# A change to a kernel

A Trainium2 kernel in Tile for eight cores. Each change is traced through the code before it is run; then its result is given, and at the end why.

## The inputs

From the reference program:

~~~python
kernel_name = 'mk_macaron_d2_jaxref_r8_5faf2a'
~~~

The reference program's inputs, by name, type and shape, before any split over the cores:

~~~text
L0_attn_x: bfloat16 [4, 512, 128]
L0_attn_W_DQ: bfloat16 [128, 32]
L0_attn_W_UQ: bfloat16 [32, 128]
L0_attn_W_QR: bfloat16 [32, 64]
L0_attn_W_DKV: bfloat16 [128, 32]
L0_attn_W_UK: bfloat16 [32, 128]
L0_attn_W_UV: bfloat16 [32, 128]
L0_attn_W_KR: bfloat16 [128, 4]
L0_attn_W_O: bfloat16 [128, 128]
L0_ffn_router_w: bfloat16 [128, 8]
L0_ffn_expert_bias: bfloat16 [8]
L0_ffn_w1: bfloat16 [8, 128, 128]
L0_ffn_w2: bfloat16 [8, 128, 128]
L0_ffn_w3: bfloat16 [8, 128, 128]
L0_ffn_sw1: bfloat16 [128, 128]
L0_ffn_sw2: bfloat16 [128, 128]
L0_ffn_sw3: bfloat16 [128, 128]
L1_attn_gate_W: bfloat16 [1152, 128]
L1_attn_value_W: bfloat16 [128, 128]
L1_attn_gamma: bfloat16 [128]
L1_attn_beta: bfloat16 [128]
L1_ffn_W_in: bfloat16 [2040, 128]
L1_ffn_b_in: bfloat16 [2040]
L1_ffn_W_out: bfloat16 [128, 2040]
~~~

## The kernel

This version passes the check below. Parts that the changes do not touch are left out, as marked.

~~~python
import numpy as np
import ml_dtypes
import concourse.bass as bass
from concourse import mybir
F32 = mybir.dt.float32
BF16 = mybir.dt.bfloat16
I32 = mybir.dt.int32
ALU = mybir.AluOpType
ACTF = mybir.ActivationFunctionType
AX = mybir.AxisListType
GROUPS = [list(range(8))]
SHIFTS = (0, -32, -16, -4, -1, 1, 4, 16, 32)
BIG = float(2 ** 20)
SCALE = float(1.0 / np.sqrt(np.float32(12.0)))
HALO = 32
LIM = 76.0 ** 2
def input_shard_spec():
    return {"L0_attn_x": (("core_a", "core_b"), None, None)}
def _tables():
    inv = 10000.0 ** (-np.arange(0, 4, 2, dtype=np.float64) / 4)
    pos = np.arange(512, dtype=np.float64)
    ang = pos[:, None] * inv
# ... lines 23 to 34 left out
    for order in ((3, 0, 2, 1), (2, 1, 0, 0)):
        q = np.concatenate([blk(tq, k) for k in order[:2]], 1)
        k_ = np.concatenate([blk(tk, k) for k in order], 1)
        rope.append(np.tile(np.concatenate([q, k_], 1), (4, 1)))
# ... lines 39 to 43 left out
    def anc(n):
        out = []
        while n > 0:
            p = (n - 1) // 2
            out.append((p, (n - 1) % 2))
            n = p
        return out
    for n in range(255):
        dst, col = (pa, n) if n < 127 else (pb, n - 127)
# ... lines 53 to 56 left out
        dst[127, col] = -BIG * ones
# ... lines 58 to 64 left out
    sel = np.stack([np.tile([1.0, 0.0], (128, 1)), np.tile([0.0, 1.0], (128, 1))])
    keep = np.tril(np.ones((128, 128)))
# ... lines 67 to 69 left out
        masks.append(np.concatenate([np.concatenate(r, 1) for r in lay], 1))
    amask = (np.stack(masks) - 1.0) * 1e30
    return const, rope, sel, amask
def kernel(tc, ins, outs):
# ... lines 74 to 81 left out
    pid = nc.partition_id()
    hid = pid % 2
    V, A, G, PE = nc.vector, nc.scalar, nc.gpsimd, nc.tensor
    def nosync(later, earlier):
        tc.add_manual_dep(
            later.ins, earlier.ins.name,
            mybir.DependencyInfo(mybir.DependencyClass.NoSync, mybir.DependencyReason.DATA),
            reason="psum group order",
        )
# ... lines 91 to 95 left out
    ):
        def wt(shape, dt, name):
            return wp.tile(shape, dt, name=name)
        def bank(shape, dt, name):
            return bp.tile(shape, dt, name=name, tag="bk")
        def st(shape, dt, name, bufs=4):
            return sp.tile(shape, dt, name=name, tag=name.split("@")[0], bufs=bufs)
        wz = wt([128, 512], BF16, "wz")
# ... lines 104 to 113 left out
        ident = const[:, 0:128]
# ... lines 115 to 125 left out
        w2 = wt([128, 9, 128], BF16, "w2")
        def wload(t, n, e0):
            nc.sync.dma_start(out=t[:, e0:e0 + 4, :], in_=ins["L0_ffn_w" + n][e0:e0 + 4, :, :].rearrange("e d h -> d e h"))
        wload(w1, "1", 0)
# ... lines 130 to 149 left out
        sel = wt([128, 2], F32, "sel")
# ... lines 151 to 170 left out
        gw = wt([128, 9, 128], BF16, "gw")
# ... lines 172 to 191 left out
        n_warm = [0]
        def warm(n, after=None):
            ps = bank([128, 512], F32, "warm%d" % n_warm[0])
            n_warm[0] += 1
            for _ in range(n):
                m = PE.matmul(ps[:], lhsT=wz[:, 0:128], rhs=wz[:], start=True, stop=True)
                if after is not None:
                    nosync(m, after)
        warm(8)
        last = {}
        def ln_stats(x, name):
            s6 = st([128, 6], F32, "s6@" + name)
            mv = st([128, 2], F32, "mv@" + name)
            rs = st([128, 1], F32, "rs@" + name)
            V.bn_stats(s6[:], x)
            V.bn_aggr(mv[:], s6[:])
            V.tensor_scalar(rs[:], mv[:, 1:2], 1e-5, None, op0=ALU.add)
            G.tensor_tensor(rs[:], rs[:], neghalf[:], op=ALU.pow)
            return mv, rs
        last = {}
        def dum(n, cols=256):
            ps = bank([128, 512], F32, "dum%d" % n_warm[0])
            n_warm[0] += 1
            for _ in range(n):
                PE.matmul(ps[:, 0:cols], lhsT=wz[:, 0:128], rhs=wz[:, 0:cols], start=True, stop=True)
        def ln_h(x, name, stats=None):
            mv, rs = stats or ln_stats(x, name)
            xm = st([128, 128], BF16, "xm@" + name)
            V.tensor_scalar(xm[:], x, mv[:, 0:1], None, op0=ALU.subtract)
            dg = st([128, 128], BF16, "dg@" + name)
            V.tensor_scalar(dg[:], ident, rs[:], None, op0=ALU.mult)
            return xm, dg
        def ln_t(xd, name, dst=None, rows=128):
            ps = bank([128, 128], F32, "hTp@" + name)
            PE.matmul(ps[0:rows, :], lhsT=xd[0][:, 0:rows], rhs=xd[1][:], start=True, stop=True)
            if dst is None:
                dst = st([128, 128], BF16, "hT@" + name)[:]
            last[name] = A.copy(dst[0:rows], ps[0:rows, :])
            return dst
        def ln_T(x, name, dst=None, prio=0, rows=128):
            with tc.high_priority(offset=prio):
                return ln_t(ln_h(x, name), name, dst, rows)
        def gating(lgp, name):
            mx = st([128, 2], F32, "mx@" + name)
            V.tensor_reduce(mx[:], lgp[:], axis=AX.X, op=ALU.max, negate=True)
            th = st([128, 2, 8], F32, "th@" + name)
            for t in range(2):
                A.activation(th[:, t, :], lgp[:, t, :], ACTF.Tanh, bias=mx[:, t:t + 1])
            om = st([128, 2, 8], F32, "om@" + name)
            V.tensor_scalar(om[:], th[:], -1.0, 1.0, op0=ALU.mult, op1=ALU.add)
            V.reciprocal(om[:], om[:])
            ex = st([128, 2, 8], F32, "ex@" + name)
            V.scalar_tensor_tensor(ex[:], th[:], 1.0, om[:], op0=ALU.add, op1=ALU.mult)
            sm = st([128, 2, 1], F32, "sm@" + name)
            V.tensor_reduce(sm[:, :, 0], ex[:], axis=AX.X, op=ALU.add)
            tb = st([128, 2, 8], F32, "tb@" + name)
            for t in range(2):
                V.scalar_tensor_tensor(tb[:, t, :], eb[:], sm[:, t, :], ex[:, t, :], op0=ALU.mult, op1=ALU.add)
            rv = st([128, 2, 1], F32, "rv@" + name)
            V.reciprocal(rv[:], sm[:])
            top = st([128, 2, 8], F32, "top@" + name)
            wg = st([128, 2, 8], BF16, "wg@" + name)
            for t in range(2):
                V.max(top[:, t, :], tb[:, t, :])
            sc = st([128, 2, 8], F32, "sc@" + name)
            V.tensor_tensor(sc[:], ex[:], rv[:].to_broadcast([128, 2, 8]), op=ALU.mult)
            for t in range(2):
                V.scalar_tensor_tensor(wg[:, t, :], tb[:, t, :], top[:, t, 1:2], sc[:, t, :], op0=ALU.is_ge, op1=ALU.mult)
            return [wg[:, t, :] for t in range(2)]
        PEM = {mybir.EngineType.PE}
        PVM = {mybir.EngineType.PE, mybir.EngineType.DVE}
        def acc(t, name):
            return ap.tile([128, 512], F32, name=name, tag="acc%d" % t)
        def keep(a, n, cols=256):
            for _ in range(n):
                PE.matmul(a[:, 512 - cols:512], lhsT=wz[:, 0:128], rhs=wz[:, 0:cols], start=False, stop=False, skip_group_check=True)
        def moe_pair(xs, hT2, name, xos, ln, order, k=0):
            hts = [hT2[:, 128 * t:128 * t + 128] for t in range(2)]
            xd = [ln_h(xs[t], "%s%d" % (ln, t)) for t in range(2)]
            wgs = []
            lgp = bank([128, 2, 8], F32, name + "_lg")
            for t in range(2):
                ln_t(xd[t], "%s%d" % (ln, t), hts[t])
                dum(2, 128)
            PE.matmul(lgp[:, 0, :], lhsT=hts[0], rhs=rwh[:], start=True, stop=True)
            y = [acc(t, "%s_y%d" % (name, t)) for t in range(2)]
            gg, sab = {}, {}
            def AB(t, e0):
                nm = "%s%d%d" % (name, t, e0)
                aps = bank([128, 4, 128], F32, nm + "a")
                bps = bank([128, 4, 128], F32, nm + "b")
                for j in range(4):
                    PE.matmul(aps[:, j, :], lhsT=w1[:, e0 + j, :], rhs=hts[t], start=True, stop=True)
                for j in range(4):
                    PE.matmul(bps[:, j, :], lhsT=w3[:, e0 + j, :], rhs=hts[t], start=True, stop=True)
                sa = st([128, 4, 128], BF16, "sa4@" + nm, 4)
                A.activation(sa[:], aps[:], ACTF.Silu)
                sab[t, e0] = sa, bps
            def GG(t, e0):
                sa, bps = sab[t, e0]
                g = st([128, 4, 128], BF16, "gg4@%s%d%d" % (name, t, e0), 4)
                V.tensor_tensor(g[:], sa[:], bps[:], op=ALU.mult)
                gg[t, e0] = g
            def E8():
                ab = bank([128, 2, 256], F32, name + "ab8")
                PE.matmul(ab[:, 0, :], lhsT=w1[:, 8, :], rhs=hT2[:, :], start=True, stop=True)
                PE.matmul(ab[:, 1, :], lhsT=w3[:, 8, :], rhs=hT2[:, :], start=True, stop=True)
                sa = st([128, 256], BF16, "sa8@" + name, 2)
                A.activation(sa[:], ab[:, 0, :], ACTF.Silu)
                g = st([128, 256], BF16, "gg8@" + name, 2)
                V.tensor_tensor(g[:], sa[:], ab[:, 1, :], op=ALU.mult)
                return g
            def RW(t, e0, E=V):
                nm = "%s%d%d" % (name, t, e0)
                rp = bank([128, 4, 128], F32, nm + "r")
                for j in range(4):
                    PE.matmul(rp[:, j, :], lhsT=wgs[t][:, e0 + j:e0 + j + 1].to_broadcast([128, 128]), rhs=ident, start=True, stop=True)
                R = st([128, 4, 128], BF16, "R@" + nm, 4)
                A.copy(R[:], rp[:])
                g = gg[t, e0]
                return E.tensor_tensor(g[:], g[:], R[:], op=ALU.mult)
            def Y(t, e0):
                for j in range(4):
                    PE.matmul(y[t][:, 0:128], lhsT=gg[t, e0][:, j, :], rhs=w2[:, e0 + j, :], start=False, stop=(e0 == 4 and j == 3), skip_group_check=True)
            AB(0, 0)
            PE.matmul(lgp[:, 1, :], lhsT=hts[1], rhs=rwh[:], start=True, stop=True)
            AB(*order[0])
            AB(*order[1])
            wgs.extend(gating(lgp, name))
            GG(0, 0)
            GG(*order[0])
            GG(*order[1])
            if name == "m1":
                AB(1, 4)
                GG(1, 4)
            RW(0, 0, G)
            last["rw"] = RW(0, 4, G)
            if name != "m1":
                AB(1, 4)
                GG(1, 4)
            g8 = E8()
            RW(1, 0)
# ... lines 334 to 338 left out
            Y(0, 4)
            V.scalar_tensor_tensor(xos[0], y[0][:, 0:128], 0.5, xs[0], op0=ALU.mult, op1=ALU.add)
            Y(1, 0)
            Y(1, 4)
            V.scalar_tensor_tensor(xos[1], y[1][:, 0:128], 0.5, xs[1], op0=ALU.mult, op1=ALU.add)
        def flat(a):
            return a.rearrange("p a d -> p (a d)")
        x0 = [flat(xall[:, bass.ds(3 - hid, 1), :]), flat(xall[:, bass.ds(hid, 1), :])]
        x1 = [wt([128, 128], F32, "x1_%d" % t) for t in range(2)]
        hT1 = wt([128, 256], BF16, "hT1")
        with tc.manual_schedule(engines=PVM):
            moe_pair(x0, hT1, "m1", [x1[t][:] for t in range(2)], "ln1", ((1, 0), (0, 4)), 3)
        nosync(G.tensor_copy(wuqp[:, :, 0:8], wuq[:].rearrange("p (h d) -> p h d", h=16)), last["rw"])
        qr_v = wqr[:].rearrange("p (h i e) -> p h i e", h=16, i=2)
        wq_v = wuqp[:, :, 8:24].rearrange("p h (i a e r) -> p h i a e r", i=2, a=2, e=2)
        for i in range(2):
            for r in range(2):
                nosync(G.tensor_copy(wq_v[:, :, i, :, :, r], qr_v[:, :, i, :].unsqueeze(2).to_broadcast([32, 16, 2, 2])), last["rw"])
        kr16 = wt([128, 2, 4, 2], BF16, "kr16")
        nosync(G.tensor_copy(kr16[:], wkr[:].rearrange("p (i e) -> p i e", i=2).unsqueeze(2).to_broadcast([128, 2, 4, 2])), last["rw"])
        G.tensor_copy(wk[:, :, 8:24], kr16[:].rearrange("p i m e -> p (i m e)").unsqueeze(1).to_broadcast([128, 16, 16]))
        nosync(G.memset(brow[0:8, 127:128], 1.0), last["rw"])
        wdT_ps = bank([32, 2, 128], BF16, "wdT_ps")
        PE.transpose(wdT_ps[:, 0, :], wdq[:], ident)
# ... lines 363 to 377 left out
        hT = wt([128, 256], BF16, "hTa")
        winT = wt([128, 2, 8, 128], BF16, "winT")
        woutT = wt([128, 2, 8, 128], BF16, "woutT")
        win2 = wt([128, 2, 8, 128], BF16, "win2")
        def wtr(kind, c, q, act=False):
            ps = bank([128, 4, 128], BF16, "wtr%s%d%d" % (kind, c, q))
            for p in range(4):
                o = 255 * (4 * q + p) + 127 * c
                PE.transpose(ps[:, p, :], win2[:, c, 4 * q + p, :] if kind == "i" else wout[:, o:o + 128], ident)
            (A.copy if act else V.tensor_copy)((winT if kind == "i" else woutT)[:, c, 4 * q:4 * q + 4], ps[:])
        def w2sub(c):
            for q in range(4):
                G.tensor_tensor(win2[:, c, 2 * q:2 * q + 2, 0:127], win[:, c, 2 * q:2 * q + 2, 0:127],
                                win[:, c, 2 * q:2 * q + 2, 127:128].to_broadcast([128, 2, 127]), op=ALU.subtract)
        QT = wt([128, 4, 256], BF16, "QT")
        QD = wt([128, 4, 128], BF16, "QD")
        KT = wt([128, 4, 256], BF16, "KT")
        KP = wt([128, 4, 256], BF16, "KP")
        hP = wt([128, 256], BF16, "hP")
        def proj(dst, col, w, src, tab, name):
            ps = bank([128, 4, 128], F32, name)
            for g in range(4):
                PE.matmul(ps[:, g, :], lhsT=w[:, 128 * g:128 * g + 128], rhs=src, start=True, stop=True)
            return V.tensor_tensor(dst[:, :, col:col + 128], ps[:], tab.unsqueeze(1).to_broadcast([128, 4, 128]), op=ALU.mult)
        def vproj(src, kb0, name):
            ps = bank([128, 2, 128], F32, name)
            for j in range(2):
                PE.matmul(ps[:, j, :], lhsT=src[:, 128 * j:128 * j + 128], rhs=wv[:], start=True, stop=True)
            V.tensor_copy(vext[:, kb0:kb0 + 2, :, 0:8], ps[:].rearrange("p j (h d) -> p j h d", h=16))
        o0t = acc(0, "oacc0")
        o0 = o0t[:, 0:144].rearrange("p (h c) -> p h c", h=16)
        o1 = ap.tile([128, 2, 16, 9], F32, name="oacc1", tag="acc1")
        def S(K, kc, Q, qc, half, name):
            pss = [bank([128, 4, 128], F32, name + "%d" % (2 * half + i)) for i in range(2)]
            for g in range(4):
                for i in range(2):
                    r = 2 * half + i
                    PE.matmul(pss[i][:, g, :],
                              lhsT=K[32 * r:32 * r + 32, g, kc:kc + 128],
                              rhs=Q[32 * r:32 * r + 32, g, qc:qc + 128], start=True, stop=True)
            pts = []
            for i in range(2):
                pt = st([128, 4, 128], BF16, "pt@" + name + "%d" % (2 * half + i), 10)
                e_ = A.activation(pt[:], pss[i][:], ACTF.Exp, scale=SCALE)
                if "exp" not in last:
                    nosync(e_, pl)
                last["exp"] = e_
                pts.append(pt)
            return pts
        def PV(pts, half, o, kb):
            for i in range(2):
                for g in range(4):
                    h = 4 * g + 2 * half + i
                    PE.matmul(o[:, h, :], lhsT=pts[i][:, g, :], rhs=vext[:, kb, h, :], start=False, stop=False, skip_group_check=True)
        sq = wt([128, 4, 768], BF16, "sq")
        nm = wt([128, 2, 16], BF16, "nm")
# ... lines 434 to 436 left out
        with tc.manual_schedule(engines={mybir.EngineType.PE, mybir.EngineType.DVE, mybir.EngineType.Pool}):
            def kp(t):
                proj(KT, 128 * t, wk_f, hT[:, 128 * t:128 * t + 128], rope[:, 256 + 128 * t:384 + 128 * t], "kp%d" % t)
            def qp(t):
                proj(QT, 128 * t, wq, hT[:, 128 * t:128 * t + 128], rope[:, 128 * t:128 * t + 128], "qp%d" % t)
            mv0, rs0 = ln_stats(x1[0][:], "ln20")
            mv1, rs1 = ln_stats(x1[1][:], "ln21")
            wtr("o", 0, 0, True)
            dum(3, 512)
            ln_t(ln_h(x1[0][:], "ln20", (mv0, rs0)), "ln20", hT[:, 0:128])
            wtr("o", 0, 1, True)
            kp(0)
            ln_t(ln_h(x1[1][:], "ln21", (mv1, rs1)), "ln21", hT[:, 128:256])
            qp(0)
            evs = [wt([128, 8, 128], BF16, "every%d" % t) for t in range(2)]
            with tc.collective(replica_groups=GROUPS, shared_outs=[e[:] for e in evs], sems=2) as cc:
                incs = [cc.remote_dma_broadcast_einops(evs[t][:], hT[:, 128 * t:128 * t + 128], remote_sem=cc.sems[t], repeat="R p f -> S p R f")
                        for t in range(2)]
                for t in range(2):
                    cc.wait_inc(cc.sems[t], incs[t], acquire=[evs[t][:]])
            pl = A.preload_act_table_set("exp_and_others")
            nosync(pl, last["ln21"])
            def mask(pts):
                for pt in pts:
                    V.tensor_tensor(pt[:], pt[:], tri.unsqueeze(1).to_broadcast([128, 4, 128]), op=ALU.mult)
            kp(1)
            ll0 = S(KT, 0, QT, 0, 0, "aLL")
            qp(1)
            ll1 = S(KT, 0, QT, 0, 1, "aLL")
            vproj(hT, 0, "vp")
            PE.matmul(o0t[:, 0:144], lhsT=zrow[:, 0:128], rhs=zrow[:, 0:144], start=True, stop=False, skip_group_check=True)
            PE.matmul(o1[:].rearrange("p a h c -> p (a h c)"), lhsT=zrow[:, 0:128], rhs=zrow[:], start=True, stop=False, skip_group_check=True)
            ls0 = S(KT, 128, QT, 0, 0, "aLs")
            mask(ll0)
            keep(o0t, 2)
            PV(ll0, 0, o0, 0)
            ls1 = S(KT, 128, QT, 0, 1, "aLs")
            mask(ll1)
            keep(o0t, 2)
            sh = (pid // 2) * 2 + 1 - hid
            ev = [e[:, bass.ds(sh, 1), :].rearrange("p a f -> p (a f)") for e in evs]
            es = wt([128, 2, 128], BF16, "es")
            G.tensor_copy(QD[:], QT[:, :, bass.ds(hid * 128, 128)])
            for g in range(4):
                G.tensor_tensor(sq[:, g, 0:256], QT[:, g, :], QT[:, g, :], op=ALU.mult)
            for g in range(4):
                G.tensor_tensor(sq[:, g, 256:512], KT[:, g, :], KT[:, g, :], op=ALU.mult)
            w2sub(0)
            w2sub(1)
            ss0 = S(KT, 128, QT, 128, 0, "ass")
            PV(ll1, 1, o0, 0)
            for t in range(2):
                V.tensor_copy(es[:, t, :], ev[t])
            V.tensor_copy(hP[:, 0:128], flat(es[:, bass.ds(hid, 1), :]))
            V.tensor_copy(hP[:, 128:256], es[:, 1, :])
            proj(KP, 0, wk_f, hP[:, 0:128], rope[:, 512:640], "kpp0")
            ss1 = S(KT, 128, QT, 128, 1, "ass")
            PV(ls0, 0, o0, 1)
            proj(KP, 128, wk_f, es[:, 1, :], rope[:, 640:768], "kpp1")
            mask(ss0)
            PV(ls1, 1, o0, 1)
            d0 = S(KP, 0, QD, 0, 0, "aD")
            keep(o0t, 1)
            PV(ss0, 0, o1[:, 0], 1)
            vproj(hP, 2, "vpp")
            mask(ss1)
            V.tensor_tensor(sq[:, :, 512:768], KP[:], KP[:], op=ALU.mult)
            d1 = S(KP, 0, QD, 0, 1, "aD")
            keep(o0t, 2)
            PV(ss1, 1, o1[:, 0], 1)
            lp0 = S(KP, 128, QT, 0, 0, "aLp")
            keep(o0t, 2)
            PV(d0, 0, o1[:, 1], 2)
            nps = bank([128, 6, 4, 4], F32, "nps")
            for k in range(6):
                for g in range(4):
                    PE.matmul(nps[:, k, g, :], lhsT=sq[:, g, 128 * k:128 * k + 128], rhs=bo, start=True, stop=True)
            V.tensor_reduce(nm[:, 0, :], nps[:, 0:2].rearrange("p k g r -> p (g r) k"), axis=AX.X, op=ALU.max)
            V.tensor_reduce(nm[:, 1, :], nps[:, 2:6].rearrange("p k g r -> p (g r) k"), axis=AX.X, op=ALU.max)
            lp1 = S(KP, 128, QT, 0, 1, "aLp")
            PV(d1, 1, o1[:, 1], 2)
            nT = bank([16, 2, 128], BF16, "nT")
            for k in range(2):
                PE.transpose(nT[:, k, :], nm[:, k, :], ident)
            V.tensor_reduce(hm[:], nT[:], axis=AX.X, op=ALU.max)
            V.tensor_tensor(hm[:, 0:1], hm[:, 0:1], hm[:, 1:2], op=ALU.mult)
            V.tensor_scalar(okf[:], hm[:, 0:1], LIM, None, op0=ALU.is_le)
            PV(lp0, 0, o0, 3)
            cps = bank([1, 1], F32, "cps")
            PE.matmul(cps[:], lhsT=okf[:], rhs=onec[0:16, :], start=True, stop=True)
            V.tensor_copy(cnt[:], cps[:])
            PV(lp1, 1, o0, 3)
        flag = nc.values_load(cnt[0:1, 0:1], min_val=0, max_val=16)
        on = wt([128, 2, 128], BF16, "on")
        osb = [st([128, 16, 9], F32, "osb@%d" % t, 2) for t in range(2)]
        for t in (1, 0):
            V.tensor_scalar(osb[t][:], o1[:, 1], sel[:, t:t + 1], None, op0=ALU.mult)
        for t in (1, 0):
            ot = o0 if t == 0 else o1[:, 0]
            tot = st([128, 16, 9], F32, "tot@%d" % t, 2)
            V.tensor_tensor(tot[:], osb[t][:], ot, op=ALU.add)
            rc = st([128, 16, 1], F32, "rc@%d" % t)
            V.reciprocal(rc[:], tot[:, :, 8:9])
            V.tensor_tensor(on[:, t, :].rearrange("p (h d) -> p h d", h=16), tot[:, :, 0:8],
                            rc[:].to_broadcast([128, 16, 8]), op=ALU.mult)
        with tc.If(flag < 16, preferred_fallthrough_block=False):
            am = wt([128, 2, 512], BF16, "am")
            nc.sync.dma_start(out=am[:], in_=amask_d[:, :, :].rearrange("h p c -> (h p) c")[bass.ds(hid * 128, 128), :].rearrange("p (t c) -> p t c", t=2))
            QTf = QT[:].rearrange("p g c -> p (g c)")
            KTf = KT[:].rearrange("p g c -> p (g c)")
            KPf = KP[:].rearrange("p g c -> p (g c)")
            vf = vext[:].rearrange("p k h c -> p k (h c)")
            with tc.For_i(0, 4, 1) as gi:
# ... lines 550 to 557 left out
                for t in range(2):
                    for r in range(4):
# ... lines 560 to 572 left out
                        for k in range(4):
                            PE.transpose(tp[:, k, :], fp[:, 128 * k:128 * k + 128], ident)
                        fpT = st([128, 4, 128], BF16, "fpT@" + nmn, 2)
                        V.tensor_copy(fpT[:], tp[:])
                        fo = bank([128, 8], F32, "fo" + nmn)
                        for k in range(4):
                            PE.matmul(fo[:], lhsT=fpT[:, k, :], rhs=vc[:, k, 9 * r:9 * r + 8], start=(k == 0), stop=(k == 3))
                        V.tensor_scalar(oc[:, t, 8 * r:8 * r + 8], fo[:], fm[:, 1:2], None, op0=ALU.mult)
                V.tensor_copy(on[:, :, bass.ds(gi * 32, 32)], oc[:])
        x2 = wt([128, 2, 128], F32, "x2")
        gwT = wt([128, 9, 128], BF16, "gwT")
        vwT = wt([128, 128], BF16, "vwT")
        with tc.manual_schedule(engines={mybir.EngineType.PE, mybir.EngineType.Activation}):
# ... lines 586 to 588 left out
            bps_ = bank([128, 16], BF16, "bT_ps")
            b_ = PE.transpose(bps_[:], brow[:], ident[0:16, 0:16])
            A.copy(win2[:, :, :, 127], bps_[:].rearrange("p (c k) -> p c k", c=2))
            wtr("o", 1, 0, True)
            wtr("o", 1, 1, True)
            dum(1, 256)
            for t in (1, 0):
                tp_ = PE.transpose(oT_ps[:, t, :], on[:, t, :], ident)
            V.tensor_copy(oT[:], oT_ps[:].rearrange("p t c -> p (t c)"))
            wtr("i", 0, 0, True)
            for t in (1, 0):
                PE.matmul(pr[:, t, :], lhsT=oT[:, 128 * t:128 * t + 128], rhs=wo[:], start=True, stop=True)
            nosync(A.preload_act_table_set("silu_and_others"), tp_)
            for t in (1, 0):
                for u_ in range(2):
                    slot = hid if t == u_ else 1 - hid
                    r_ = slice(64 * u_, 64 * u_ + 64)
                    V.tensor_tensor(flat(x2[:][r_, bass.ds(slot, 1), :]), pr[r_, t, :], x1[t][r_, :], op=ALU.add)
            wtr("i", 0, 1, True)
            wtr("i", 1, 0, True)
            wtr("i", 1, 1, True)
            x3 = [wt([128, 128], F32, "x3_%d" % t) for t in range(2)]
            hT3 = wt([128, 256], BF16, "hT3")
        with tc.manual_schedule(engines=PVM):
            moe_pair([x2[:, t, :] for t in range(2)], hT3, "m2", [x3[t][:] for t in range(2)], "ln3", ((0, 4), (1, 0)), 2)
        def fff_pair(xs, name, hs, outs_, k0, stats=None):
            y = [acc(t, "%s_y%d" % (name, t)) for t in range(2)]
            hts, lg, act = {}, {}, {}
            def L(t, q, c):
                p = bank([128, 4, 128], F32, "%s%d%d%d" % (name, t, q, c))
                first = None
                for j in range(4):
                    m = PE.matmul(p[:, j, :], lhsT=winT[:, c, 4 * q + j, :], rhs=hts[t], start=(j == 0), stop=False, skip_group_check=True)
                    if first is None:
                        first = m
                    else:
                        nosync(m, first)
                lg[t, q, c] = p
            def D(t, q):
                dec = st([128, 4, 128], BF16, "dec@%s%d%d" % (name, t, q), 4)
                V.tensor_scalar(dec[:], lg[t, q, 0][:], 0.0, None, op0=ALU.is_gt)
                act[t, q] = st([128, 2, 4, 128], BF16, "act@%s%d%d" % (name, t, q), 4)
                return dec
            def P(t, q, c, dec):
                PE.matmul(lg[t, q, c][:], lhsT=(pathA, pathB)[c], rhs=dec[:], start=False, stop=True, skip_group_check=True)
                A.activation(act[t, q][:, c], lg[t, q, c][:], ACTF.Silu)
            def Y(t, q, c):
                for j in range(4):
                    PE.matmul(y[t][:, 0:128], lhsT=act[t, q][:, c, j, :], rhs=woutT[:, c, 4 * q + j, :],
                              start=(q == 0 and j == 0 and c == 0), stop=(q == 1 and j == 3 and c == 1), skip_group_check=True)
            def res(t):
                with tc.high_priority(offset=60):
                    V.scalar_tensor_tensor(outs_[t], y[t][:, 0:128], 0.5, xs[t], op0=ALU.mult, op1=ALU.add)
# ... lines 642 to 682 left out
        x4 = [wt([128, 128], F32, "x4_%d" % t) for t in range(2)]
        with tc.manual_schedule(engines=PEM):
            ps = bank([128, 4, 128], BF16, "gwTp1")
            for n in range(4):
                PE.transpose(ps[:, n, :], gw[:, 4 + n, :], ident)
            A.copy(gwT[:, 4:8], ps[:])
            ps = bank([128, 4, 128], BF16, "gwTp0")
            for n in range(4):
                PE.transpose(ps[:, n, :], gw[:, n, :], ident)
            A.copy(gwT[:, 0:4], ps[:])
            ps = bank([128, 2, 128], BF16, "gvTp")
            PE.transpose(ps[:, 0, :], gw[:, 8, :], ident)
            PE.transpose(ps[:, 1, :], vw[:], ident)
            A.copy(gwT[:, 8, :], ps[:, 0, :])
            A.copy(vwT[:], ps[:, 1, :])
            fff_pair([x3[t][:] for t in range(2)], "f1", hF[0:2], [x4[t][:] for t in range(2)], 3)
        vx = wt([128, 256 + 2 * HALO], BF16, "vx")
        edge = wt([128, 2 * HALO], BF16, "edge")
        edges = wt([128, 8, 2 * HALO], BF16, "edges")
        ORDER = (1, 2, 3, 4, 5, 6, 7, 8)
        ths = []
        xb4 = []
        x5 = [wt([128, 128], F32, "x5_%d" % t) for t in range(2)]
        o = [acc(t, "go%d" % t) for t in range(2)]
        pgs = [wt([128, 9, 128], BF16, "pg%d" % t) for t in range(2)]
        base = [HALO, HALO + 128]
        hop = [192, -64]
        def vtok(t, s_):
            v0 = vx[:, base[t] + s_:base[t] + s_ + 64]
            return bass.AP(tensor=v0.tensor, offset=v0.offset, ap=[list(v0.ap[0]), [hop[t], 2], [1, 64]])
        def vsum(t):
            PE.matmul(o[t][:, 0:128], lhsT=wz[:, 0:128], rhs=wz[:, 0:128], start=True, stop=False, skip_group_check=True)
            for n in range(9):
                for c in range(2):
                    c0 = base[t] + SHIFTS[n] + c * hop[t]
                    PE.matmul(o[t][64 * c:64 * c + 64, 0:128], lhsT=vx[:, c0:c0 + 64], rhs=halfI, start=False, stop=False, skip_group_check=True)
        def prod(t, n0):
            v0 = vx[:, base[t] + SHIFTS[n0]:base[t] + SHIFTS[n0] + 64]
            v2 = bass.AP(tensor=v0.tensor, offset=v0.offset, ap=[list(v0.ap[0]), [SHIFTS[n0 + 1] - SHIFTS[n0], 2], [hop[t], 2], [1, 64]])
            sl = slice(n0 - 1, n0 + 1)
            V.tensor_tensor(pgs[t][:, sl, :].rearrange("p s (c k) -> p s c k", c=2),
                            ths[t][:, sl, :].rearrange("p s (c k) -> p s c k", c=2), v2, op=ALU.mult)
        def psum(t, slots, last_=False):
            for i in slots:
                PE.matmul(o[t][:, 0:128], lhsT=pgs[t][:, i, :], rhs=halfI, start=False, stop=(last_ and i == slots[-1]), skip_group_check=True)
        def two(a):
            return a.rearrange("p (c k) -> p c k", c=2)
        hts = []
        def vproj5(t, hT):
            vps = bank([128, 128], F32, "vps%d" % t)
            PE.matmul(vps[:], lhsT=vwT[:], rhs=hT, start=True, stop=True)
            return vps
        def gates(t):
            hT = hts[t]
            th = wt([128, 9, 128], BF16, "gth%d" % t)
            ths.append(th)
            for q in range(2):
                gp = bank([128, 4, 128], F32, "gp%d%d" % (t, q))
                for j in range(4):
                    PE.matmul(gp[:, j, :], lhsT=gwT[:, ORDER[4 * q + j], :], rhs=hT, start=True, stop=True)
                A.activation(th[:, 4 * q:4 * q + 4, :], gp[:], ACTF.Tanh, scale=0.5)
            gp = bank([128, 128], F32, "gp%d2" % t)
            PE.matmul(gp[:], lhsT=gwT[:, 0, :], rhs=hT, start=True, stop=True)
            A.activation(th[:, 8, :], gp[:], ACTF.Tanh, scale=0.5)
            xb = wt([128, 128], F32, "xb4_%d" % t)
            G.tensor_tensor(xb[:], x4[t][:], bet[:], op=ALU.add)
            xb4.append(xb)
        def mid(t):
            V.tensor_tensor(two(pgs[t][:, 8, :]), two(ths[t][:, 8, :]), vtok(t, 0), op=ALU.mult)
        with tc.manual_schedule(engines=PVM):
# ... lines 753 to 758 left out
            vps = vproj5(0, hts[0])
            V.tensor_copy(edge[:, 0:HALO], vps[:, 0:HALO])
            V.tensor_copy(edge[:, HALO:2 * HALO], vps[:, 128 - HALO:128])
            V.tensor_copy(vtok(0, 0), two(vps[:]))
            with tc.collective(replica_groups=GROUPS, shared_outs=[edges[:]], sems=1) as cc:
                (recv,) = cc.sems
                inc = cc.remote_dma_broadcast_einops(edges[:], edge[:], remote_sem=recv, repeat="R p f -> S p R f")
                cc.wait_inc(recv, inc, acquire=[edges[:]])
            gates(0)
            dg1 = st([128, 128], BF16, "dg@ln51")
            V.tensor_scalar(dg1[:], ident, st1[1][:], None, op0=ALU.mult)
            dum(1, 256)
            hts.append(ln_t((xm1, dg1), "ln51"))
            dum(2, 128)
            vps = vproj5(1, hts[1])
            V.tensor_copy(vtok(1, 0), two(vps[:]))
            gates(1)
            mid(0)
            vsum(1)
            for n in (1, 3, 5, 7):
                prod(1, n)
            mid(1)
            ex_ = edges[:, bass.ds((pid // 2) * 2 + 1 - hid, 1), :].rearrange("p a f -> p (a f)")
            V.tensor_copy(vx[:, 0:HALO], ex_[:, HALO:2 * HALO])
            V.tensor_copy(vx[:, HALO + 256:2 * HALO + 256], ex_[:, 0:HALO])
            for n in (1, 3, 5, 7):
                prod(0, n)
            psum(1, tuple(range(9)), True)
            dum(1, 256)
            vsum(0)
            psum(0, (8, 0, 1, 2, 3, 4, 5, 6, 7), True)
            dum(8, 512)
            def sx(x, nm_):
                s6 = st([128, 6], F32, "s6@" + nm_)
                V.bn_stats(s6[:], x)
                return s6
            def ag(s6, nm_):
                mv = st([128, 2], F32, "mv@" + nm_)
                V.bn_aggr(mv[:], s6[:])
                return mv
            def rsq(mv, nm_):
                rs = st([128, 1], F32, "rs@" + nm_)
                V.tensor_scalar(rs[:], mv[:, 1:2], 1e-5, None, op0=ALU.add)
                G.tensor_tensor(rs[:], rs[:], neghalf[:], op=ALU.pow)
                return rs
            us = [st([128, 128], F32, "u@%d" % t, 2) for t in range(2)]
            def mku(t, mv):
                V.scalar_tensor_tensor(us[t][:], o[t][:, 0:128], mv[:, 0:1], gam[:], op0=ALU.subtract, op1=ALU.mult)
            def mkx(t, rs):
                V.scalar_tensor_tensor(x5[t][:], us[t][:], rs[:], xb4[t][:], op0=ALU.mult, op1=ALU.add)
            def mkm(t, mv):
                xm = st([128, 128], BF16, "xm@f2n%d" % t)
                V.tensor_scalar(xm[:], x5[t][:], mv[:, 0:1], None, op0=ALU.subtract)
                return xm
            def mkd(t, rs):
                dg = st([128, 128], BF16, "dg@f2n%d" % t)
                V.tensor_scalar(dg[:], ident, rs[:], None, op0=ALU.mult)
                return dg
            a1 = sx(o[1][:, 0:128], "lng1")
            m1_ = ag(a1, "lng1")
            a0 = sx(o[0][:, 0:128], "lng0")
            r1 = rsq(m1_, "lng1")
            m0 = ag(a0, "lng0")
            mku(1, m1_)
            r0 = rsq(m0, "lng0")
            mkx(1, r1)
            a1 = sx(x5[1][:], "f2n1")
            mku(0, m0)
            f1_ = ag(a1, "f2n1")
            mkx(0, r0)
            r1 = rsq(f1_, "f2n1")
            a0 = sx(x5[0][:], "f2n0")
            xm1 = mkm(1, f1_)
            f0 = ag(a0, "f2n0")
            dg1 = mkd(1, r1)
            r0 = rsq(f0, "f2n0")
            xm0 = mkm(0, f0)
            dg0 = mkd(0, r0)
        ress = [wt([128, 128], BF16, "res%d" % t) for t in range(2)]
        with tc.manual_schedule(engines=PEM):
# ... lines 839 to 860 left out
~~~

## The check

Each version is built for the chip and then run in the instruction-level simulator with its race detector on. The run must end, and the outputs must be finite and agree with the reference within bounds. A version can fail by a data race, a semaphore race, a deadlock, NaN or inf, wrong values, a read of memory that it has not written, or a refusal by the build. The simulator fills memory that was never written with NaN and refuses most reads of bytes that still belong to an earlier tile. Tile gives a tile its slot at its first write; tiles of one tag take their slots in the order in which the code first writes them, while other ready work may be reordered; a deadlock over slots is found when the kernel is built.

## Change 1, to the kernel above

~~~diff
--- before.py
+++ after.py
@@ -214,29 +214,33 @@
             n_warm[0] += 1
             for _ in range(n):
                 PE.matmul(ps[:, 0:cols], lhsT=wz[:, 0:128], rhs=wz[:, 0:cols], start=True, stop=True)
-        def ln_h(x, name, stats=None):
-            mv, rs = stats or ln_stats(x, name)
+        def ln_x(x, mv, name):
             xm = st([128, 128], BF16, "xm@" + name)
             V.tensor_scalar(xm[:], x, mv[:, 0:1], None, op0=ALU.subtract)
+            return xm
+        def ln_h(x, name, stats=None, xm=None):
+            mv, rs = stats or ln_stats(x, name)
+            xm = xm or ln_x(x, mv, name)
             dg = st([128, 128], BF16, "dg@" + name)
             V.tensor_scalar(dg[:], ident, rs[:], None, op0=ALU.mult)
             return xm, dg
-        def ln_t(xd, name, dst=None, rows=128):
+        def ln_t(xd, name, dst=None, rows=128, dve=False):
             ps = bank([128, 128], F32, "hTp@" + name)
             PE.matmul(ps[0:rows, :], lhsT=xd[0][:, 0:rows], rhs=xd[1][:], start=True, stop=True)
             if dst is None:
                 dst = st([128, 128], BF16, "hT@" + name)[:]
-            last[name] = A.copy(dst[0:rows], ps[0:rows, :])
+            last[name] = (V.tensor_copy if dve else A.copy)(dst[0:rows], ps[0:rows, :])
             return dst
         def ln_T(x, name, dst=None, prio=0, rows=128):
             with tc.high_priority(offset=prio):
                 return ln_t(ln_h(x, name), name, dst, rows)
-        def gating(lgp, name):
+        def gating(lgp, name, filler):
             mx = st([128, 2], F32, "mx@" + name)
             V.tensor_reduce(mx[:], lgp[:], axis=AX.X, op=ALU.max, negate=True)
             th = st([128, 2, 8], F32, "th@" + name)
             for t in range(2):
                 A.activation(th[:, t, :], lgp[:, t, :], ACTF.Tanh, bias=mx[:, t:t + 1])
+            filler()
             om = st([128, 2, 8], F32, "om@" + name)
             V.tensor_scalar(om[:], th[:], -1.0, 1.0, op0=ALU.mult, op1=ALU.add)
             V.reciprocal(om[:], om[:])
@@ -260,6 +264,7 @@
             return [wg[:, t, :] for t in range(2)]
         PEM = {mybir.EngineType.PE}
         PVM = {mybir.EngineType.PE, mybir.EngineType.DVE}
+        PVA = {mybir.EngineType.PE, mybir.EngineType.DVE, mybir.EngineType.Activation}
         def acc(t, name):
             return ap.tile([128, 512], F32, name=name, tag="acc%d" % t)
         def keep(a, n, cols=256):
@@ -267,7 +272,9 @@
                 PE.matmul(a[:, 512 - cols:512], lhsT=wz[:, 0:128], rhs=wz[:, 0:cols], start=False, stop=False, skip_group_check=True)
         def moe_pair(xs, hT2, name, xos, ln, order, k=0):
             hts = [hT2[:, 128 * t:128 * t + 128] for t in range(2)]
-            xd = [ln_h(xs[t], "%s%d" % (ln, t)) for t in range(2)]
+            sts = [ln_stats(xs[t], "%s%d" % (ln, t)) for t in range(2)]
+            xms = [ln_x(xs[t], sts[t][0], "%s%d" % (ln, t)) for t in range(2)]
+            xd = [ln_h(xs[t], "%s%d" % (ln, t), sts[t], xms[t]) for t in range(2)]
             wgs = []
             lgp = bank([128, 2, 8], F32, name + "_lg")
             for t in range(2):
@@ -312,13 +319,12 @@
                 return E.tensor_tensor(g[:], g[:], R[:], op=ALU.mult)
             def Y(t, e0):
                 for j in range(4):
-                    PE.matmul(y[t][:, 0:128], lhsT=gg[t, e0][:, j, :], rhs=w2[:, e0 + j, :], start=False, stop=(e0 == 4 and j == 3), skip_group_check=True)
+                    last["y"] = PE.matmul(y[t][:, 0:128], lhsT=gg[t, e0][:, j, :], rhs=w2[:, e0 + j, :], start=False, stop=(e0 == 4 and j == 3), skip_group_check=True)
             AB(0, 0)
             PE.matmul(lgp[:, 1, :], lhsT=hts[1], rhs=rwh[:], start=True, stop=True)
+            wgs.extend(gating(lgp, name, lambda: GG(0, 0)))
             AB(*order[0])
             AB(*order[1])
-            wgs.extend(gating(lgp, name))
-            GG(0, 0)
             GG(*order[0])
             GG(*order[1])
             if name == "m1":
@@ -346,7 +352,7 @@
         x0 = [flat(xall[:, bass.ds(3 - hid, 1), :]), flat(xall[:, bass.ds(hid, 1), :])]
         x1 = [wt([128, 128], F32, "x1_%d" % t) for t in range(2)]
         hT1 = wt([128, 256], BF16, "hT1")
-        with tc.manual_schedule(engines=PVM):
+        with tc.manual_schedule(engines=PVA):
             moe_pair(x0, hT1, "m1", [x1[t][:] for t in range(2)], "ln1", ((1, 0), (0, 4)), 3)
         nosync(G.tensor_copy(wuqp[:, :, 0:8], wuq[:].rearrange("p (h d) -> p h d", h=16)), last["rw"])
         qr_v = wqr[:].rearrange("p (h i e) -> p h i e", h=16, i=2)
@@ -439,14 +445,18 @@
                 proj(KT, 128 * t, wk_f, hT[:, 128 * t:128 * t + 128], rope[:, 256 + 128 * t:384 + 128 * t], "kp%d" % t)
             def qp(t):
                 proj(QT, 128 * t, wq, hT[:, 128 * t:128 * t + 128], rope[:, 128 * t:128 * t + 128], "qp%d" % t)
-            mv0, rs0 = ln_stats(x1[0][:], "ln20")
-            mv1, rs1 = ln_stats(x1[1][:], "ln21")
+            st0 = ln_stats(x1[0][:], "ln20")
+            st1 = ln_stats(x1[1][:], "ln21")
+            xd0 = ln_x(x1[0][:], st0[0], "ln20")
+            xd1 = ln_x(x1[1][:], st1[0], "ln21")
             wtr("o", 0, 0, True)
-            dum(3, 512)
-            ln_t(ln_h(x1[0][:], "ln20", (mv0, rs0)), "ln20", hT[:, 0:128])
-            wtr("o", 0, 1, True)
+            xd0 = ln_h(x1[0][:], "ln20", st0, xd0)
+            ln_t(xd0, "ln20", hT[:, 0:128])
+            xd1 = ln_h(x1[1][:], "ln21", st1, xd1)
+            dum(2, 128)
+            ln_t(xd1, "ln21", hT[:, 128:256])
             kp(0)
-            ln_t(ln_h(x1[1][:], "ln21", (mv1, rs1)), "ln21", hT[:, 128:256])
+            dum(1, 512)
             qp(0)
             evs = [wt([128, 8, 128], BF16, "every%d" % t) for t in range(2)]
             with tc.collective(replica_groups=GROUPS, shared_outs=[e[:] for e in evs], sems=2) as cc:
@@ -460,19 +470,22 @@
                 for pt in pts:
                     V.tensor_tensor(pt[:], pt[:], tri.unsqueeze(1).to_broadcast([128, 4, 128]), op=ALU.mult)
             kp(1)
+            dum(2, 512)
             ll0 = S(KT, 0, QT, 0, 0, "aLL")
             qp(1)
+            dum(1, 256)
             ll1 = S(KT, 0, QT, 0, 1, "aLL")
             vproj(hT, 0, "vp")
             PE.matmul(o0t[:, 0:144], lhsT=zrow[:, 0:128], rhs=zrow[:, 0:144], start=True, stop=False, skip_group_check=True)
             PE.matmul(o1[:].rearrange("p a h c -> p (a h c)"), lhsT=zrow[:, 0:128], rhs=zrow[:], start=True, stop=False, skip_group_check=True)
+            wtr("o", 0, 1)
             ls0 = S(KT, 128, QT, 0, 0, "aLs")
             mask(ll0)
-            keep(o0t, 2)
+            keep(o0t, 3)
             PV(ll0, 0, o0, 0)
             ls1 = S(KT, 128, QT, 0, 1, "aLs")
             mask(ll1)
-            keep(o0t, 2)
+            keep(o0t, 3)
             sh = (pid // 2) * 2 + 1 - hid
             ev = [e[:, bass.ds(sh, 1), :].rearrange("p a f -> p (a f)") for e in evs]
             es = wt([128, 2, 128], BF16, "es")
@@ -490,47 +503,49 @@
             V.tensor_copy(hP[:, 0:128], flat(es[:, bass.ds(hid, 1), :]))
             V.tensor_copy(hP[:, 128:256], es[:, 1, :])
             proj(KP, 0, wk_f, hP[:, 0:128], rope[:, 512:640], "kpp0")
+            keep(o0t, 1)
             ss1 = S(KT, 128, QT, 128, 1, "ass")
             PV(ls0, 0, o0, 1)
+            mask(ss0)
+            keep(o0t, 2)
+            d0 = S(KP, 0, QD, 0, 0, "aD")
+            PV(ls1, 1, o0, 1)
             proj(KP, 128, wk_f, es[:, 1, :], rope[:, 640:768], "kpp1")
-            mask(ss0)
-            PV(ls1, 1, o0, 1)
-            d0 = S(KP, 0, QD, 0, 0, "aD")
             keep(o0t, 1)
+            mask(ss1)
+            d1 = S(KP, 0, QD, 0, 1, "aD")
             PV(ss0, 0, o1[:, 0], 1)
             vproj(hP, 2, "vpp")
-            mask(ss1)
             V.tensor_tensor(sq[:, :, 512:768], KP[:], KP[:], op=ALU.mult)
-            d1 = S(KP, 0, QD, 0, 1, "aD")
             keep(o0t, 2)
+            lp0 = S(KP, 128, QT, 0, 0, "aLp")
             PV(ss1, 1, o1[:, 0], 1)
-            lp0 = S(KP, 128, QT, 0, 0, "aLp")
-            keep(o0t, 2)
-            PV(d0, 0, o1[:, 1], 2)
             nps = bank([128, 6, 4, 4], F32, "nps")
             for k in range(6):
                 for g in range(4):
                     PE.matmul(nps[:, k, g, :], lhsT=sq[:, g, 128 * k:128 * k + 128], rhs=bo, start=True, stop=True)
             V.tensor_reduce(nm[:, 0, :], nps[:, 0:2].rearrange("p k g r -> p (g r) k"), axis=AX.X, op=ALU.max)
             V.tensor_reduce(nm[:, 1, :], nps[:, 2:6].rearrange("p k g r -> p (g r) k"), axis=AX.X, op=ALU.max)
+            PV(d0, 0, o1[:, 1], 2)
             lp1 = S(KP, 128, QT, 0, 1, "aLp")
-            PV(d1, 1, o1[:, 1], 2)
             nT = bank([16, 2, 128], BF16, "nT")
             for k in range(2):
                 PE.transpose(nT[:, k, :], nm[:, k, :], ident)
             V.tensor_reduce(hm[:], nT[:], axis=AX.X, op=ALU.max)
             V.tensor_tensor(hm[:, 0:1], hm[:, 0:1], hm[:, 1:2], op=ALU.mult)
             V.tensor_scalar(okf[:], hm[:, 0:1], LIM, None, op0=ALU.is_le)
-            PV(lp0, 0, o0, 3)
+            PV(d1, 1, o1[:, 1], 2)
             cps = bank([1, 1], F32, "cps")
             PE.matmul(cps[:], lhsT=okf[:], rhs=onec[0:16, :], start=True, stop=True)
             V.tensor_copy(cnt[:], cps[:])
+            PV(lp0, 0, o0, 3)
+            osb = [st([128, 16, 9], F32, "osb@%d" % t, 2) for t in range(2)]
+            for t in (1, 0):
+                V.tensor_scalar(osb[t][:], o1[:, 1], sel[:, t:t + 1], None, op0=ALU.mult)
             PV(lp1, 1, o0, 3)
+        nosync(A.preload_act_table_set("silu_and_others"), last["exp"])
         flag = nc.values_load(cnt[0:1, 0:1], min_val=0, max_val=16)
         on = wt([128, 2, 128], BF16, "on")
-        osb = [st([128, 16, 9], F32, "osb@%d" % t, 2) for t in range(2)]
-        for t in (1, 0):
-            V.tensor_scalar(osb[t][:], o1[:, 1], sel[:, t:t + 1], None, op0=ALU.mult)
         for t in (1, 0):
             ot = o0 if t == 0 else o1[:, 0]
             tot = st([128, 16, 9], F32, "tot@%d" % t, 2)
@@ -579,6 +594,7 @@
                             PE.matmul(fo[:], lhsT=fpT[:, k, :], rhs=vc[:, k, 9 * r:9 * r + 8], start=(k == 0), stop=(k == 3))
                         V.tensor_scalar(oc[:, t, 8 * r:8 * r + 8], fo[:], fm[:, 1:2], None, op0=ALU.mult)
                 V.tensor_copy(on[:, :, bass.ds(gi * 32, 32)], oc[:])
+            A.preload_act_table_set("silu_and_others")
         x2 = wt([128, 2, 128], F32, "x2")
         gwT = wt([128, 9, 128], BF16, "gwT")
         vwT = wt([128, 128], BF16, "vwT")
@@ -596,9 +612,9 @@
                 tp_ = PE.transpose(oT_ps[:, t, :], on[:, t, :], ident)
             V.tensor_copy(oT[:], oT_ps[:].rearrange("p t c -> p (t c)"))
             wtr("i", 0, 0, True)
+            dum(1, 128)
             for t in (1, 0):
                 PE.matmul(pr[:, t, :], lhsT=oT[:, 128 * t:128 * t + 128], rhs=wo[:], start=True, stop=True)
-            nosync(A.preload_act_table_set("silu_and_others"), tp_)
             for t in (1, 0):
                 for u_ in range(2):
                     slot = hid if t == u_ else 1 - hid
@@ -607,9 +623,10 @@
             wtr("i", 0, 1, True)
             wtr("i", 1, 0, True)
             wtr("i", 1, 1, True)
+            dum(2, 512)
             x3 = [wt([128, 128], F32, "x3_%d" % t) for t in range(2)]
             hT3 = wt([128, 256], BF16, "hT3")
-        with tc.manual_schedule(engines=PVM):
+        with tc.manual_schedule(engines=PVA):
             moe_pair([x2[:, t, :] for t in range(2)], hT3, "m2", [x3[t][:] for t in range(2)], "ln3", ((0, 4), (1, 0)), 2)
         def fff_pair(xs, name, hs, outs_, k0, stats=None):
             y = [acc(t, "%s_y%d" % (name, t)) for t in range(2)]
@@ -683,8 +700,9 @@
         x4 = [wt([128, 128], F32, "x4_%d" % t) for t in range(2)]
         with tc.manual_schedule(engines=PEM):
             ps = bank([128, 4, 128], BF16, "gwTp1")
+            ylast = last["y"]
             for n in range(4):
-                PE.transpose(ps[:, n, :], gw[:, 4 + n, :], ident)
+                nosync(PE.transpose(ps[:, n, :], gw[:, 4 + n, :], ident), ylast)
             A.copy(gwT[:, 4:8], ps[:])
             ps = bank([128, 4, 128], BF16, "gwTp0")
             for n in range(4):
@@ -710,10 +728,11 @@
         def vtok(t, s_):
             v0 = vx[:, base[t] + s_:base[t] + s_ + 64]
             return bass.AP(tensor=v0.tensor, offset=v0.offset, ap=[list(v0.ap[0]), [hop[t], 2], [1, 64]])
-        def vsum(t):
-            PE.matmul(o[t][:, 0:128], lhsT=wz[:, 0:128], rhs=wz[:, 0:128], start=True, stop=False, skip_group_check=True)
-            for n in range(9):
-                for c in range(2):
+        def vsum(t, cs=None, first=True):
+            if first:
+                PE.matmul(o[t][:, 0:128], lhsT=wz[:, 0:128], rhs=wz[:, 0:128], start=True, stop=False, skip_group_check=True)
+            for c, n in cs or [(c, n) for c in range(2) for n in range(9)]:
+                if True:
                     c0 = base[t] + SHIFTS[n] + c * hop[t]
                     PE.matmul(o[t][64 * c:64 * c + 64, 0:128], lhsT=vx[:, c0:c0 + 64], rhs=halfI, start=False, stop=False, skip_group_check=True)
         def prod(t, n0):
@@ -722,6 +741,11 @@
             sl = slice(n0 - 1, n0 + 1)
             V.tensor_tensor(pgs[t][:, sl, :].rearrange("p s (c k) -> p s c k", c=2),
                             ths[t][:, sl, :].rearrange("p s (c k) -> p s c k", c=2), v2, op=ALU.mult)
+        def half(n0, c):
+            s0, ds_ = SHIFTS[n0], SHIFTS[n0 + 1] - SHIFTS[n0]
+            v0 = vx[:, base[0] + s0 + c * hop[0]:base[0] + s0 + c * hop[0] + 64]
+            v2 = bass.AP(tensor=v0.tensor, offset=v0.offset, ap=[list(v0.ap[0]), [ds_, 2], [1, 64]])
+            V.tensor_tensor(pgs[0][:, n0 - 1:n0 + 1, 64 * c:64 * c + 64], ths[0][:, n0 - 1:n0 + 1, 64 * c:64 * c + 64], v2, op=ALU.mult)
         def psum(t, slots, last_=False):
             for i in slots:
                 PE.matmul(o[t][:, 0:128], lhsT=pgs[t][:, i, :], rhs=halfI, start=False, stop=(last_ and i == slots[-1]), skip_group_check=True)
@@ -768,24 +792,24 @@
             dg1 = st([128, 128], BF16, "dg@ln51")
             V.tensor_scalar(dg1[:], ident, st1[1][:], None, op0=ALU.mult)
             dum(1, 256)
-            hts.append(ln_t((xm1, dg1), "ln51"))
+            hts.append(ln_t((xm1, dg1), "ln51", dve=True))
             dum(2, 128)
             vps = vproj5(1, hts[1])
             V.tensor_copy(vtok(1, 0), two(vps[:]))
             gates(1)
             mid(0)
             vsum(1)
+            vsum(0, [(0, n) for n in (0, 5, 6, 7, 8)] + [(1, n) for n in (0, 1, 2, 3, 4)])
             for n in (1, 3, 5, 7):
                 prod(1, n)
             mid(1)
-            ex_ = edges[:, bass.ds((pid // 2) * 2 + 1 - hid, 1), :].rearrange("p a f -> p (a f)")
-            V.tensor_copy(vx[:, 0:HALO], ex_[:, HALO:2 * HALO])
-            V.tensor_copy(vx[:, HALO + 256:2 * HALO + 256], ex_[:, 0:HALO])
-            for n in (1, 3, 5, 7):
-                prod(0, n)
+            for n in (5, 7):
+                half(n, 0)
+            for n in (1, 3):
+                half(n, 1)
             psum(1, tuple(range(9)), True)
             dum(1, 256)
-            vsum(0)
+            vsum(0, [(0, n) for n in (1, 2, 3, 4)] + [(1, n) for n in (5, 6, 7, 8)], False)
             psum(0, (8, 0, 1, 2, 3, 4, 5, 6, 7), True)
             dum(8, 512)
             def sx(x, nm_):
@@ -815,13 +839,20 @@
                 V.tensor_scalar(dg[:], ident, rs[:], None, op0=ALU.mult)
                 return dg
             a1 = sx(o[1][:, 0:128], "lng1")
+            ex_ = edges[:, bass.ds((pid // 2) * 2 + 1 - hid, 1), :].rearrange("p a f -> p (a f)")
+            V.tensor_copy(vx[:, 0:HALO], ex_[:, HALO:2 * HALO])
+            V.tensor_copy(vx[:, HALO + 256:2 * HALO + 256], ex_[:, 0:HALO])
             m1_ = ag(a1, "lng1")
+            for n in (1, 3):
+                half(n, 0)
+            r1 = rsq(m1_, "lng1")
+            for n in (5, 7):
+                half(n, 1)
+            mku(1, m1_)
             a0 = sx(o[0][:, 0:128], "lng0")
-            r1 = rsq(m1_, "lng1")
             m0 = ag(a0, "lng0")
-            mku(1, m1_)
+            mkx(1, r1)
             r0 = rsq(m0, "lng0")
-            mkx(1, r1)
             a1 = sx(x5[1][:], "f2n1")
             mku(0, m0)
             f1_ = ag(a1, "f2n1")
~~~

### Trace

1. Hunks in diff order.
- `ln_x` split out of `ln_h`; `ln_t` gains `dve`; `gating` gains `filler`. Tags `xm`, `dg`, bank `hTp`.
- `PVA` adds Activation to the fixed order; `moe_pair` takes all stats, then both `xm`, then both `dg`; `GG(0, 0)` moves into `gating`; `last["y"]` is new.
- Attention: `xd0`, `xd1` split; `dum` counts change; `wtr("o", 0, 1)` moves and evacuates on VectorE; `keep` counts change.
- Attention second half: `S`, `PV`, `mask` and `proj` are permuted; `osb` moves before `PV(lp1, ...)`; the silu table preload moves, and one is added in the `If`.
- `nosync(..., ylast)` on the first gate transposes.
- `vsum` gains `cs` and `first`; `half` is new; `ln_t(..., dve=True)` for ln51.
- Gate section: `prod(0, n)` becomes eight `half` calls, and the two halo copies into `vx` move below `a1 = sx(o[1]...)`.

2. `ln_x`/`ln_h`. Does `xm or ln_x(...)` produce a second tile? Each caller passes the tile returned by `ln_x`, or None; the same `xm` then reaches `PE.matmul(ps[0:rows, :], lhsT=xd[0]...)`. Tag `xm` has `bufs=4` and two tiles live. No shortage there.

3. `gating(..., lambda: GG(0, 0))`. `GG(0, 0)` reads `sab[0, 0]`, which `AB(0, 0)` set just above. `lgp[:, 1, :]` is written by the matmul immediately before `gating`. Under `PVA`, ScalarE's program order is Silu of AB(0,0), then the two Tanh, then the Silus of `order`. Tanh needs `mx`, from VectorE's reduction, which precedes GG(0,0) on VectorE. None of these waits points at later work, and the bank pair of AB(0,0) is released earlier than before. Lines 334 to 338 of `moe_pair` are left out.

4. `pt` slots: ten. The allocation order is ll0, ll1, ls0, ls1, ss0 (slots 0 to 9), then ss1 needs ll0, d0 needs ll1, d1 needs ls0, lp0 needs ls1, lp1 needs ss0. In PE order, `PV(ll0)` precedes ss1; `PV(ll1)` precedes d0; `PV(ls0)` precedes d1; `PV(ls1)` precedes lp0; `PV(ss0)` precedes lp1. Every reuse has its release earlier in the text.

5. Are the permuted reads fed? d0 and d1 read `KP[..., 0:128]`, written by `proj(KP, 0, ...)`, and `QD`, written by GpSimd earlier. lp0 reads KP columns 128 to 255, after `proj(KP, 128, ...)`. The `sq[:, :, 512:768]` product follows both projections and precedes `nps`. `PV(d0, ..., 2)` needs vext block 2, written by `vproj(hP, 2, ...)` above it. `osb` reads `o1[:, 1]` after `PV(d0)` and `PV(d1)`, its only two contributors; the remaining `PV(lp1)` goes to `o0`, another tile.

6. `keep` writes columns 256 to 511 of `o0t` without `start`; o0 uses 0 to 143, so the sums are untouched. The moved `wtr("o", 0, 1)` is a VectorE read of bf16 PSUM, which the Trainium skill's PSUM page allows at element alignment. `dve=True` likewise copies fp32 PSUM to SBUF on VectorE. Both are legal.

7. Table preloads. The silu load is tied to `last["exp"]`, and the `If` body reloads silu at its end. Later Silu and Tanh users follow both paths. The `ylast` link points from gate transposes to an earlier matmul, so it closes forwards only.

8. Gate geometry. `base = [32, 160]`, `hop = [192, -64]`. Token tile 0 fills vx columns 32 to 95 and 224 to 287; tile 1 fills 160 to 223 and 96 to 159. Interior is 32 to 287; the halos are 0 to 31 and 288 to 319. The printed writers of the halos are only the two copies from `ex_`.

9. First `vsum(0, ...)` list. For c=0 and n in 0, 5 to 8, shifts are 0, 1, 4, 16, 32: starts 32 to 64, ends at most 127. For c=1 and n in 0 to 4, shifts are 0, -32, -16, -4, -1: starts 192 to 224, ends at most 287. All interior, written by the `vtok` copies. The early `half` calls match: `half(5,0)`, `half(7,0)` span 33 to 127; `half(1,1)`, `half(3,1)` span 192 to 286. These are fed.

10. Second list: `vsum(0, [(0, n) for n in (1, 2, 3, 4)] + [(1, n) for n in (5, 6, 7, 8)], False)`. First trip, c=0, n=1: c0 = 32 - 32 = 0, so `lhsT=vx[:, 0:64]`, including halo 0 to 31. Middle, c=0, n=4: c0 = 31, including column 31. Last, c=1, n=8: c0 = 32 + 32 + 192 = 256, columns 256 to 319, including 288 to 319. Who has written those by then? The code before this has `mid(1)`, four `half`, `psum(1)` and `dum(1, 256)`, with no halo write. The copy `V.tensor_copy(vx[:, 0:HALO], ...)` now stands after `a1 = sx(o[1][:, 0:128], "lng1")`, below `psum(0, ...)` and `dum(8, 512)`.

11. Could the dependency still make PE wait for that copy? Dependencies follow the traced access history: a read traced before the write gives write-after-read, so the copy waits for the matmul. PE and DVE are also held to the written order by `manual_schedule(engines=PVM)`. Nothing lets the later copy feed the earlier read.

12. The same holds for `psum(0, (8, 0, 1, ...), True)`. Slot 8 comes from `mid(0)`. Slot 0 is `pgs[0][:, 0, :]`, all 128 columns; `half(1, 1)` wrote columns 64 to 127 only, while `half(1, 0)`, which writes 0 to 63, now comes after `m1_ = ag(...)`. Slots 4 to 7 lack columns 64 to 127, since `half(5, 1)` and `half(7, 1)` come later. `pgs` is a fresh `wt` tile and no printed line clears it. Even if lines 753 to 758 set the halos of `vx`, the missing halves of `pgs[0]` stay unfilled in the printed lines.

13. Consequence: PE reads SBUF bytes that nothing has written. The fill is NaN, so `o[0]` would be NaN afterwards, but the unwritten read comes first. This is ordered on every schedule, so it is no race, and no earlier place traced above breaks.

14. Forecast: the attention and MoE reordering hold; the gate section reads `vx` halos and half of `pgs[0]` ahead of their only printed writers, with certainty. The expected first failure is a read of never-written memory; NaN on the way is the next closest description of the same fault.

Verdict before the run: it reads memory that it has not written, or goes out of bounds (chance of passing: 4 in 100).

### Result

The version read memory that it had not written, or went out of bounds.

~~~text
concourse.bass_interp.WorkerFailure: Worker process crashed during simulation: 1 (exit code 1), 2 (exit code 1), 3 (exit code 1), 4 (exit code 1), 5 (exit code 1), 6 (exit code 1), 7 (exit code 1), 8 (exit code 1)
Worker 1 raised RuntimeError: Attempt to read data for sbuf tensor vx_1501 (id: 234) accessed memory that's partially uninitialized
(The other workers' errors are in this exception's `raised`, and on stderr.)
~~~

## Trying a fix

Steps 10 to 12 found this fault: the message's `vx_1501` is `vx`, whose halo columns the second `vsum(0, ...)` reads unwritten. A repair must put both halo copies before those matmuls and the four late `half` calls before `psum(0, ...)`; moving the readers keeps the early statistics of `o[1]`.

~~~diff
--- before.py
+++ after.py
@@ -810,7 +810,4 @@
             psum(1, tuple(range(9)), True)
             dum(1, 256)
-            vsum(0, [(0, n) for n in (1, 2, 3, 4)] + [(1, n) for n in (5, 6, 7, 8)], False)
-            psum(0, (8, 0, 1, 2, 3, 4, 5, 6, 7), True)
-            dum(8, 512)
             def sx(x, nm_):
                 s6 = st([128, 6], F32, "s6@" + nm_)
@@ -849,4 +846,7 @@
             for n in (5, 7):
                 half(n, 1)
+            vsum(0, [(0, n) for n in (1, 2, 3, 4)] + [(1, n) for n in (5, 6, 7, 8)], False)
+            psum(0, (8, 0, 1, 2, 3, 4, 5, 6, 7), True)
+            dum(8, 512)
             mku(1, m1_)
             a0 = sx(o[0][:, 0:128], "lng0")
~~~

The two lists of `vsum(0, ...)` cover all 18 pairs, and the eight `half` calls fill both halves of slots 0 to 7 before `psum(0, ...)`. PE keeps its order, and `a0 = sx(o[0]...)` still follows the closing matmul. `a1` waits only for `psum(1, ...)`, so no cycle forms between PE and VectorE. The remaining risk is a race or wrong value that the crash hid, in this section or in the left-out tail. Chance of passing: 91 in 100.

The patched version passed the check.

The run shows no refused read of unwritten bytes, and no race or wrong value, on the paths that it executed; the patched version was not run on a chip. It cures the fault. It gives up only the change's early place for the closing matmuls of `o[0]` and for `dum(8, 512)`, and keeps the early `a1`. Moving both copies and the four late `half` calls above those matmuls would also mend it, at the cost of that early `a1`.

## Why change 1 failed

The rule is the check's own: a plain matmul may not read memory that nothing has written. And in straight-line Tile code a write traced after a read cannot feed it. Before the change the two copies from `ex_` and all `prod(0, n)` calls stood above `vsum(0)`.

A chip would be harmed too (not run): by the code's data flow it would sum whatever bytes lay in the halos and in the unfilled halves of `pgs[0]`, since the two halo copies and the four late `half` calls that fill them are traced after these reads.

The trace in hindsight. The forecast was right, and step 10 decided it. Its column numbers recount correctly, as do those of steps 8, 9 and 12.

Step 3 is false in "the bank pair of AB(0,0) is released earlier": only `bps` is, since `aps` is read by the Silu, which did not move. Step 5 is loose in "its only two contributors": the `zrow` start matmul on `o1[:]` is a third writer, though an earlier one. Neither touches the verdict.

Step 12's second fault, the partly written `pgs[0]`, was not reached in the first run; the patched version lacks it. The result settles step 12's doubt over lines 753 to 758: they did not fill all of `vx`.

To carry over. When copies that fill a buffer's edges are moved later in a kernel, compute the column range of each instruction that reads the buffer, and check that every column's writer comes before it in the code; partial writes such as `half` need the same check for each slot.
